# Phase-3 image load moved to the ScalarE DMA queue and split in two, with the side-work slots shifted

A Trainium2 kernel in raw Bass, reviewed for correctness before it was run.

## The reference

~~~python
import numpy as np
import jax
import jax.numpy as jnp
def _softmax(x, axis=-1):
    return jax.nn.softmax(x, axis=axis)
def _gelu(x):
    return jax.nn.gelu(x, approximate=True)
def _silu(x):
    return jax.nn.silu(x)
def _sigmoid(x):
    return jax.nn.sigmoid(x)
def _layernorm(x, axis=-1, eps=1e-05):
    m = jnp.mean(x, axis=axis, keepdims=True)
    v = jnp.var(x, axis=axis, keepdims=True)
    return (x - m) / jnp.sqrt(v + eps)
def _scatter_add(tgt, idx, src, axis=0):
    return tgt.at[idx].add(src)
def _segment_sum(src, seg, n):
    return jax.ops.segment_sum(src, seg, n)
kernel_name = 'mk_metaformer_d1_conv_nchw384_r4_bbacc4'
def setup_inputs(seed: int=0):
    np.random.seed(seed)
    _w = jnp.asarray
    def _rec_inputs():
        import jax
        import jax.numpy as jnp
        _gk = jax.random.key(seed)
        x = -0.0001372 + 0.9999 * jax.random.normal(jax.random.fold_in(_gk, 1), (4, 96, 56, 56), jnp.float32)
        return x
    x = _rec_inputs()
    def _L0_conv_setup():
        import jax, jax.numpy as jnp
        import numpy as np
        SP = 8
        def unfold3(x):
            b, c, hc, wc = x.shape
            xp = jnp.pad(x, ((0, 0), (0, 0), (1, 1), (1, 1)))
            return jnp.stack([xp[:, :, i:i + hc, j:j + wc] for i in range(3) for j in range(3)], axis=2)
        def fold3(y):
            b, _, hc, wc = y.shape
            yp = jnp.pad(y, ((0, 0), (0, 0), (1, 1), (1, 1)))
            out = jnp.zeros((b, hc, wc), y.dtype)
            for k2, (i, j) in enumerate([(i, j) for i in range(3) for j in range(3)]):
                out = out + yp[:, k2, 2 - i:2 - i + hc, 2 - j:2 - j + wc]
            return out
        def _stoken_forward(xs, qkv_w, proj_w, proj_b):
            B, C, H, W = xs.shape
            heads = 8
            hd = C // heads
            hh, ww = (H // SP, W // SP)
            n, p = (hh * ww, SP * SP)
            scale = C ** (-0.5)
            xg = xs.reshape(B, C, hh, SP, ww, SP)
            pix = xg.transpose(0, 2, 4, 3, 5, 1).reshape(B, n, p, C)
            sf = xg.mean(axis=(3, 5))
            sf9 = unfold3(sf).reshape(B, C, 9, n).transpose(0, 3, 1, 2)
            aff = jax.nn.softmax(jnp.einsum('bnpc,bnck->bnpk', pix, sf9) * scale, axis=-1)
            aff = jax.lax.stop_gradient(aff)
            aff_sum = fold3(aff.sum(2).transpose(0, 2, 1).reshape(B, 9, hh, ww))[:, None]
            sft = jnp.einsum('bnpc,bnpk->bnck', pix, aff)
            sft = fold3(sft.transpose(0, 2, 3, 1).reshape(B * C, 9, hh, ww)).reshape(B, C, hh, ww)
            sft = sft / (aff_sum + 1e-12)
            qkv = jnp.einsum('oc,bchw->bohw', qkv_w, sft).reshape(B, heads, 3 * hd, n)
            q, k, v = jnp.split(qkv, 3, axis=2)
            attn = jnp.einsum('bhdn,bhdm->bhnm', k, q) * hd ** (-0.5)
            attn = jax.nn.softmax(attn, axis=-2)
            out = jnp.einsum('bhdn,bhnm->bhdm', v, attn).reshape(B, C, hh, ww)
            out = jnp.einsum('oc,bchw->bohw', proj_w, out) + proj_b[None, :, None, None]
            sf9 = unfold3(out).reshape(B, C, 9, n).transpose(0, 3, 1, 2)
            pix_out = jnp.einsum('bnck,bnpk->bncp', sf9, aff)
            return pix_out.reshape(B, hh, ww, C, SP, SP).transpose(0, 3, 1, 4, 2, 5).reshape(B, C, H, W)
        key = jax.random.key(seed)
        ks = jax.random.split(key, 3)
        B, C, H, W = (4, 96, 56, 56)
        xs = jax.random.normal(ks[0], (B, C, H, W), jnp.float32)
        xl = jnp.zeros((1,), jnp.float32)
        qkv_w = jax.random.normal(ks[1], (3 * C, C), jnp.float32) * 0.02
        proj_w = jax.random.normal(ks[2], (C, C), jnp.float32) * 0.02
        proj_b = jnp.zeros((C,), jnp.float32)
        return {'xs': xs, 'xl': xl, 'qkv_w': qkv_w, 'proj_w': proj_w, 'proj_b': proj_b}
    _L0_conv_all = _L0_conv_setup()
    _L0_conv_in = {k: v for k, v in _L0_conv_all.items() if k in ('xl', 'qkv_w', 'proj_w', 'proj_b')}
    del _L0_conv_all
    def _L0_ffn_setup():
        import jax, jax.numpy as jnp
        import numpy as np
        NUM_EXPERTS = 4
        TOP_K = 2
        DIM = 96
        HID = 4 * DIM
        key = jax.random.key(seed)
        ks = jax.random.split(key, 5)
        B, S = (16, 512)
        scale_in = 1.0 / np.sqrt(DIM)
        scale_hid = 1.0 / np.sqrt(HID)
        return {'x': jax.random.normal(ks[0], (B, S, DIM), dtype=jnp.float32), 'gate_w': jax.random.normal(ks[1], (DIM, NUM_EXPERTS), dtype=jnp.float32) * scale_in, 'gate_b': jnp.zeros((NUM_EXPERTS,), dtype=jnp.float32), 'w1': jax.random.normal(ks[2], (NUM_EXPERTS, DIM, HID), dtype=jnp.float32) * scale_in, 'b1': jnp.zeros((NUM_EXPERTS, HID), dtype=jnp.float32), 'w2': jax.random.normal(ks[3], (NUM_EXPERTS, HID, DIM), dtype=jnp.float32) * scale_hid, 'b2': jnp.zeros((NUM_EXPERTS, DIM), dtype=jnp.float32)}
    _L0_ffn_all = _L0_ffn_setup()
    _L0_ffn_in = {k: v for k, v in _L0_ffn_all.items() if k in ('gate_w', 'gate_b', 'w1', 'b1', 'w2', 'b2')}
    del _L0_ffn_all
    return {'x': x, 'L0_conv_xl': _L0_conv_in['xl'], 'L0_conv_qkv_w': _L0_conv_in['qkv_w'], 'L0_conv_proj_w': _L0_conv_in['proj_w'], 'L0_conv_proj_b': _L0_conv_in['proj_b'], 'L0_ffn_gate_w': _L0_ffn_in['gate_w'], 'L0_ffn_gate_b': _L0_ffn_in['gate_b'], 'L0_ffn_w1': _L0_ffn_in['w1'], 'L0_ffn_b1': _L0_ffn_in['b1'], 'L0_ffn_w2': _L0_ffn_in['w2'], 'L0_ffn_b2': _L0_ffn_in['b2']}
def reference(x, L0_conv_xl, L0_conv_qkv_w, L0_conv_proj_w, L0_conv_proj_b, L0_ffn_gate_w, L0_ffn_gate_b, L0_ffn_w1, L0_ffn_b1, L0_ffn_w2, L0_ffn_b2):
    import jax
    import jax.numpy as jnp
    def _L0_conv_ref(xs, xl, qkv_w, proj_w, proj_b):
        import jax, jax.numpy as jnp
        import numpy as np
        SP = 8
        def unfold3(x):
            b, c, hc, wc = x.shape
            xp = jnp.pad(x, ((0, 0), (0, 0), (1, 1), (1, 1)))
            return jnp.stack([xp[:, :, i:i + hc, j:j + wc] for i in range(3) for j in range(3)], axis=2)
        def fold3(y):
            b, _, hc, wc = y.shape
            yp = jnp.pad(y, ((0, 0), (0, 0), (1, 1), (1, 1)))
            out = jnp.zeros((b, hc, wc), y.dtype)
            for k2, (i, j) in enumerate([(i, j) for i in range(3) for j in range(3)]):
                out = out + yp[:, k2, 2 - i:2 - i + hc, 2 - j:2 - j + wc]
            return out
        def _stoken_forward(xs, qkv_w, proj_w, proj_b):
            B, C, H, W = xs.shape
            heads = 8
            hd = C // heads
            hh, ww = (H // SP, W // SP)
            n, p = (hh * ww, SP * SP)
            scale = C ** (-0.5)
            xg = xs.reshape(B, C, hh, SP, ww, SP)
            pix = xg.transpose(0, 2, 4, 3, 5, 1).reshape(B, n, p, C)
            sf = xg.mean(axis=(3, 5))
            sf9 = unfold3(sf).reshape(B, C, 9, n).transpose(0, 3, 1, 2)
            aff = jax.nn.softmax(jnp.einsum('bnpc,bnck->bnpk', pix, sf9) * scale, axis=-1)
            aff = jax.lax.stop_gradient(aff)
            aff_sum = fold3(aff.sum(2).transpose(0, 2, 1).reshape(B, 9, hh, ww))[:, None]
            sft = jnp.einsum('bnpc,bnpk->bnck', pix, aff)
            sft = fold3(sft.transpose(0, 2, 3, 1).reshape(B * C, 9, hh, ww)).reshape(B, C, hh, ww)
            sft = sft / (aff_sum + 1e-12)
            qkv = jnp.einsum('oc,bchw->bohw', qkv_w, sft).reshape(B, heads, 3 * hd, n)
            q, k, v = jnp.split(qkv, 3, axis=2)
            attn = jnp.einsum('bhdn,bhdm->bhnm', k, q) * hd ** (-0.5)
            attn = jax.nn.softmax(attn, axis=-2)
            out = jnp.einsum('bhdn,bhnm->bhdm', v, attn).reshape(B, C, hh, ww)
            out = jnp.einsum('oc,bchw->bohw', proj_w, out) + proj_b[None, :, None, None]
            sf9 = unfold3(out).reshape(B, C, 9, n).transpose(0, 3, 1, 2)
            pix_out = jnp.einsum('bnck,bnpk->bncp', sf9, aff)
            return pix_out.reshape(B, hh, ww, C, SP, SP).transpose(0, 3, 1, 4, 2, 5).reshape(B, C, H, W)
        return _stoken_forward(xs, qkv_w, proj_w, proj_b)
    def _L0_ffn_ref(x, gate_w, gate_b, w1, b1, w2, b2):
        import jax, jax.numpy as jnp
        import numpy as np
        NUM_EXPERTS = 4
        TOP_K = 2
        DIM = 96
        HID = 4 * DIM
        scores = jnp.einsum('bsd,de->bse', x, gate_w) + gate_b
        probs = jax.nn.softmax(scores, axis=-1)
        topk_vals, topk_idx = jax.lax.top_k(probs, TOP_K)
        mask = jnp.sum(jax.nn.one_hot(topk_idx, NUM_EXPERTS, dtype=probs.dtype), axis=-2)
        masked = probs * mask
        masked = masked / (jnp.sum(masked, axis=-1, keepdims=True) + 1e-09)
        h = jax.nn.gelu(jnp.einsum('bsd,edh->ebsh', x, w1) + b1[:, None, None, :], approximate=False)
        y = jnp.einsum('ebsh,ehd->ebsd', h, w2) + b2[:, None, None, :]
        out = jnp.einsum('bse,ebsd->bsd', masked, y)
        return out
    def _gn(v, G=32, eps=1e-05):
        B_, C_, H_, W_ = v.shape
        g = v.reshape(B_, G, C_ // G, H_, W_)
        m = jnp.mean(g, axis=(2, 3, 4), keepdims=True)
        s = jnp.var(g, axis=(2, 3, 4), keepdims=True)
        return ((g - m) / jnp.sqrt(s + eps)).reshape(v.shape)
    def _ln_c(v, eps=1e-06):
        m = jnp.mean(v, axis=1, keepdims=True)
        s = jnp.var(v, axis=1, keepdims=True)
        return (v - m) / jnp.sqrt(s + eps)
    def _ln_t(v, eps=1e-05):
        m = jnp.mean(v, axis=-1, keepdims=True)
        s = jnp.var(v, axis=-1, keepdims=True)
        return (v - m) / jnp.sqrt(s + eps)
    def _to_tokens(v):
        B_, C_, H_, W_ = v.shape
        return v.reshape(B_, C_, H_ * W_).transpose(0, 2, 1)
    def _from_tokens(t, like):
        B_, C_, H_, W_ = like.shape
        return t.transpose(0, 2, 1).reshape(B_, C_, H_, W_)
    x = x + _L0_conv_ref(_ln_c(x), L0_conv_xl, L0_conv_qkv_w, L0_conv_proj_w, L0_conv_proj_b)
    t = _to_tokens(x)
    t = t + _L0_ffn_ref(_ln_t(t), L0_ffn_gate_w, L0_ffn_gate_b, L0_ffn_w1, L0_ffn_b1, L0_ffn_w2, L0_ffn_b2)
    x = _from_tokens(t, x)
    return x
_drawn_inputs = setup_inputs
def setup_inputs(seed=0):
    import zlib
    import numpy as np
    out = dict(_drawn_inputs(seed))
    spreads = {'L0_conv_proj_b': (0.0, 0.1),
     'L0_ffn_gate_b': (0.0, 0.1),
     'L0_ffn_b1': (0.0, 0.1),
     'L0_ffn_b2': (0.0, 0.1)}
    factors = {'L0_conv_qkv_w': 8.0, 'L0_conv_proj_w': 8.0}
    for name, (base, spread) in spreads.items():
        noise = np.random.default_rng([zlib.crc32(name.encode()), seed]).standard_normal(out[name].shape)
        drawn = base * np.exp(spread * noise) if base else spread * noise
        out[name] = jnp.asarray(drawn.astype(out[name].dtype))
    for name, factor in factors.items():
        out[name] = (out[name] * factor).astype(out[name].dtype)
    return out
~~~

## The kernel before

This version passed the check below.

Parts that the change does not touch are left out, as marked.

~~~python
from contextlib import ExitStack
import numpy as np
import concourse.bass as bass
from concourse import mybir
F32 = mybir.dt.float32
F16 = mybir.dt.float16
ALU = mybir.AluOpType
ACT = mybir.ActivationFunctionType
AX = mybir.AxisListType
B, C, H, W = 4, 96, 56, 56
SP = 8
G = H // SP
GP = G + 2
N = G * G
K9 = 3 * GP
PT = 2 * W
TU = SP * W // PT
UT = TU * PT
U = B * G
T = G * TU
IMG = H * W
TOK = B * IMG
HEADS = 8
HD = C // HEADS
E = 4
HID = 4 * C
CH = HID // 128
CB = C + 1
WS = 64.0
BANK = 512
ZONE = 32
NEG = -1.0e30
def constants():
# ... lines 34 to 39 left out
    below = np.tile((e[None, :] < e[:, None]).reshape(1, E * E), (128, 1))
    rank = np.tile((e - 1.5)[None], (128, 1))
    table = np.concatenate([np.eye(128), np.tile(near, (1, 3)), mean, below, rank], axis=1)
    inner = np.zeros((GP, GP))
    inner[1:-1, 1:-1] = 1.0
    row = np.tile(np.concatenate([inner.reshape(-1), np.zeros(9)]), (1, B))
    return table.astype(np.float32), row.astype(np.float32)
AW = GP * GP + 9
def build(nc, x, xtok, table, inner, wqkv, wproj, bproj, gate_w, gate_b, w1, b1, w2, b2, gates, out):
    with ExitStack() as ctx:
        def sb(name, shape, dt=F32):
            return ctx.enter_context(nc.sbuf_tensor(name, shape, dt))
        def sem(name):
            return ctx.enter_context(nc.semaphore(name))
# ... lines 54 to 74 left out
        xt = sb("xt", [PT, 2, T, CB])
        xm = xt[:, 0, :, 0:C]
        x16 = xt[:, 1, :, :].rearrange("p t c -> p (t c)").bitcast(F16)[:, 0:2 * T * C].rearrange(
            "p (t h c) -> p t h c", h=2, c=C)
# ... lines 79 to 81 left out
        minus_half = sb("minus_half", [PT, 1])
        sf = sb("sf", [C, GP * GP])
        aff = sb("aff", [PT, T, K9])
        affs = sb("affs", [PT, 2, T])
        aff16 = sb("aff16", [PT, T, 3 * ZONE], F16)
        affT = sb("affT", [3 * ZONE, TOK], F16)
        sft = sb("sft", [CB, B * N])
        zeros = sb("zeros", [PT, CB])
        sftT = sb("sftT", [N, B, C])
        srec = sb("srec", [N, B])
        sfn = sb("sfn", [C, B, N])
        xnC = sb("xnC", [C, IMG])
        q = xnC[0:HD, 0:HEADS * B * N].rearrange("p (h n) -> p h n", h=HEADS)
        k = xnC[0:HD, HEADS * B * N:2 * HEADS * B * N].rearrange("p (h n) -> p h n", h=HEADS)
        vT = sb("vT", [N, B, C])
        xhl = sb("xhl", [CB, 2, TOK], F16)
        ao = sb("ao", [N, B, C])
        aoT = sb("aoT", [CB, B, AW])
        so = sb("so", [3 * ZONE, U, C], F16)
        asm = sb("asm", [N, 3, B * HEADS])
        gl = sb("gl", [PT, T, E])
        gs = sb("gs", [PT, 4, T])
        gc = sb("gc", [PT, T, E * E])
        ga = sb("ga", [PT, 2, T, E])
        gT = sb("gT", [T * E, PT])
        big = sb("big", [128, 8 * CH * UT], F16)
        w1_st = big[0:CB, 0:2 * E * HID].bitcast(F32)
        w2_st = big[:, 2 * E * HID:2 * E * HID + 2 * E * CH * C].bitcast(F32)
        prob = big[0:N, 0:2 * B * HEADS * N].bitcast(F32).rearrange("p (b h n) -> p b h n", b=B, h=HEADS)
        probT = big[0:N, 2 * B * HEADS * N:4 * B * HEADS * N].bitcast(F32).rearrange(
            "p (b h n) -> p b h n", b=B, h=HEADS)
        HW_ = CH * UT
        h32 = [big[:, 2 * i * HW_:2 * (i + 1) * HW_].bitcast(F32).rearrange("p (c n) -> p c n", c=CH)
               for i in range(2)]
        hh = [big[:, (4 + i) * HW_:(5 + i) * HW_].rearrange("p (c n) -> p c n", c=CH) for i in range(2)]
        hl = [big[:, (6 + i) * HW_:(7 + i) * HW_].rearrange("p (c n) -> p c n", c=CH) for i in range(2)]
        gb = [sb(f"gb{i}", [C, E, UT]) for i in range(3)]
        res = [sb(f"res{i}", [C, UT]) for i in range(3)]
        acc = [sb(f"acc{i}", [C, UT]) for i in range(2)]
        ps = ctx.enter_context(nc.psum_tensor("ps", [128, 8, BANK], F32))
        names = """consts_in xt_in0 xt_in1 xm_in init_done pool_init weights_ready split_step
            moments_ready rstd_ready xn_ready sf_done sf_ready xnC_done xnC_ready
            logits_done shifted exp_ready aff_ready aff_hi aff_lo sft_done sft_ready affT_done affT_ready
            attn_pe attn_dve attn_act attn_step so_hi so_lo norm1_step norm3_step
            side_done side_read x2_ready x2_hi x2_lo xhl_ready gate_shifted gate_exp gate_ready gT_copied gates_out
            z_done hh_ready h_ready hl_ready y_done y_read sum_done unit_in0 unit_in1 unit_in2
            out_stored0 out_stored1 out_stored2""".split()
        S = {n: sem(n) for n in names}
        N_CONST = 11
        block = ctx.enter_context(nc.Block())
        def rowcols(b, r):
            return bass.ds(b * IMG + r * UT, UT)
        SIDE, Y = 7, 6
        PIX, MEAN, SCALE, TURN, GATE, GT = 1, 8, 11, 13, 21, 24
        early = {PIX + r: ("pix", r) for r in range(G)} | {TURN + r: ("turn", r) for r in range(G)}
        early |= {GATE: ("gate", 0), GT: ("gT", 0)}
        SLOTS = G * E
        order = []
        for slot in range(SLOTS):
            if slot in early:
                order.append(early[slot])
            if slot % E == 0:
                order.append(("res", slot // E))
        alone = [v for v in order if v[0] != "res"]
        def visit(b, kind, r):
            if isinstance(b, int) and b == -1:
                return alone.index((kind, r))
            if isinstance(b, int) and b == B - 1:
                return len(alone) + (B - 1) * len(order) + r
            return b * len(order) + (len(alone) + order.index((kind, r)))
        def banks_of(b):
            n = BANK // C
            return (2 * b, range(0, n)), (2 * b + 1, range(n, G))
        def buf(r):
            return r % 2 if r < G - 1 else 2
        def uses(b, r):
            return b * 3 + (r // 2 + 1) if r < G - 1 else b + 1
        @block.sync
        def _(sp):
            def load_phase1(b):
                sp.dma_start(xt[:, b % 2, :, 0:C], xtok[:, b, :, :]).then_inc(S[f"xt_in{b % 2}"], 16)
            load_phase1(0)
            for dst, src in ((tab[:], table), (wqkv_sb[:], wqkv), (wproj_sb[0:C, :], wproj),
                             (wproj_sb[C:CB, :], bproj), (gate_st[0:C, :], gate_w), (gate_st[C:CB, :], gate_b)):
                sp.dma_start(dst, src).then_inc(S["consts_in"], 16)
            load_phase1(1)
            for dst, src in ((w1_st[0:C, :], w1), (w1_st[C:CB, :], b1), (w2_st, w2), (b2_sb[:], b2)):
                sp.dma_start(dst, src).then_inc(S["consts_in"], 16)
            sp.wait_ge(S["init_done"], 1)
            sp.dma_start(aoT[C:CB, :, :], inner.rearrange("o (b n) -> o b n", b=B)).then_inc(S["consts_in"], 16)
            for b in range(2, B):
                sp.wait_ge(S["sft_done"], b - 1)
                load_phase1(b)
            def load_phase3(b):
                sp.dma_start(xm, xtok[:, bass.ds(b, 1), :, :].rearrange("p o t c -> p (o t) c")
                             ).then_inc(S["xm_in"], 16)
            def load_unit(b, r, with_gates=True):
                k_ = buf(r)
                sp.dma_start(res[k_][:], x[:, rowcols(b, r)]).then_inc(S[f"unit_in{k_}"], 16)
                sp.dma_start(gb[k_][:], gates[:, rowcols(b, r)].unsqueeze(0).to_broadcast([C, E, UT])
                             ).then_inc(S[f"unit_in{k_}"], 16)
            def store_unit(b, r):
                k_ = buf(r)
                sp.wait_ge(S["sum_done"], b * SLOTS + ((r + 1) * E + 2))
                sp.dma_start(out[:, rowcols(b, r)], res[k_][:]).then_inc(S[f"out_stored{k_}"], 16)
                sp.wait_ge(S[f"out_stored{k_}"], uses(b, r) * 16)
            sp.wait_ge(S["sft_done"], B - 1)
            load_phase3(0)
            sp.wait_ge(S["gates_out"], 16)
            for r in (0, 1, G - 1):
                load_unit(0, r)
            with sp.Fori(0, B - 1) as b:
                sp.wait_ge(S["x2_lo"], b * G + G)
                load_phase3(b + 1)
                for r in range(G):
                    store_unit(b, r)
                    if r < 4:
                        load_unit(b, r + 2)
                    else:
                        if r == 4:
                            sp.wait_ge(S["gates_out"], b * 16 + 32)
                        load_unit(b + 1, r - 4 if r < G - 1 else r)
            for r in range(G):
                store_unit(B - 1, r)
                if r < 4:
                    load_unit(B - 1, r + 2)
        @block.gpsimd
        def _(pool):
            for n, (what, value) in enumerate(((xt[:, :, :, C:CB], 1.0), (minus_half[:], -0.5),
                                               (xhl[C:CB, 0, :], 1.0), (xhl[C:CB, 1, :], 0.0))):
                pool.memset(what, value).then_inc(S["pool_init"], 1)
                pool.wait_ge(S["pool_init"], n + 1)
            def inverse_deviation(n):
                pool.wait_ge(S["moments_ready"], n + 1)
                pool.tensor_tensor(rstd[:], mom[:, 4, :], minus_half[:].to_broadcast([PT, T]),
                                   ALU.pow).then_inc(S["rstd_ready"], 1)
            with pool.Fori(0, B + 1) as n:
                inverse_deviation(n)
            def add_experts(b, last):
                for r in range(G):
                    for e in range(E):
                        if not last and r * E + e == MEAN:
                            inverse_deviation(b + (B + 1))
                        n = b * SLOTS + (r * E + e)
                        pool.wait_ge(S["y_read"], n + 2)
                        pool.wait_ge(S["sum_done"], n + 2)
                        pool.tensor_tensor(res[buf(r)][:], res[buf(r)][:], acc[e % 2][:], ALU.add
                                           ).then_inc(S["sum_done"], 1)
            with pool.Fori(0, B - 1) as b:
                add_experts(b, False)
            add_experts(B - 1, True)
        @block.scalar
        def _(act):
            act.wait_ge(S["init_done"], 1)
            for b in range(B):
                for r in range(G):
                    act.wait_ge(S["xnC_done"], b * G + r + 1)
                    act.copy(xnC[:, r * UT:(r + 1) * UT], ps[0:C, 3 + r % 2, 0:UT]).then_inc(S["xnC_ready"], 1)
                act.wait_ge(S["shifted"], b + 1)
                act.activation(aff[:], aff[:], ACT.Exp, scale=float(C) ** -0.5).then_inc(S["exp_ready"], 1)
                act.wait_ge(S["aff_ready"], b + 1)
                for zone in (0, 2):
                    act.copy(aff16[:, :, zone * ZONE:zone * ZONE + K9], aff[:]).then_inc(S["aff_hi"], 1)
                for r in range(G):
                    act.wait_ge(S["affT_done"], b * G + r + 1)
                    act.copy(affT[:, rowcols(b, r)], ps[0:3 * ZONE, r % 2, 0:UT // 2].bitcast(F16)
                             ).then_inc(S["affT_ready"], 1)
            act.wait_ge(S["attn_pe"], 3)
            act.copy(k.rearrange("p (a h) n -> p a (h n)", h=2), ps[0:HD, 4:8, 0:2 * B * N]
                     ).then_inc(S["attn_act"], 1)
            act.wait_ge(S["attn_dve"], 5)
            act.activation(prob, prob, ACT.Exp, scale=float(HD) ** -0.5).then_inc(S["attn_act"], 1)
            for b in range(B):
                act.wait_ge(S["attn_pe"], 9 + b)
                for bank, rows in banks_of(b):
                    ins = act.copy(so[0:ZONE, b * G + rows[0]:b * G + rows[-1] + 1, :],
                                   ps[0:ZONE, bank, 0:len(rows) * C].rearrange("p (n c) -> p n c", c=C))
                ins.then_inc(S["so_hi"], 1)
                act.wait_ge(S["so_hi"], 2 * b + 1)
                act.copy(so[ZONE:2 * ZONE, b * G:(b + 1) * G, :], so[0:ZONE, b * G:(b + 1) * G, :]
                         ).then_inc(S["so_hi"], 1)
            def side(b, slot, img):
                r = slot - SCALE - 1
                if 0 <= r < G:
                    act.wait_ge(S["x2_ready"], img * G + (r + 1))
                    act.copy(x16[:, r * TU:(r + 1) * TU, 0, :], xm[:, r * TU:(r + 1) * TU, :]
                             ).then_inc(S["x2_hi"], 1)
                r = slot - TURN
                if 0 <= r < G:
                    n = visit(b, "turn", r)
                    act.wait_ge(S["side_done"], n + 1)
                    act.copy(xhl[0:C, :, rowcols(img, r)],
                             ps[0:C, SIDE, 0:UT].bitcast(F16).rearrange("p (h n) -> p h n", h=2)
                             ).then_inc(S["side_read"], 1)
                if slot == GATE + 1:
                    act.wait_ge(S["gate_shifted"], img + 1)
                    act.activation(gl[:], gl[:], ACT.Exp, scale=1.0 / WS).then_inc(S["gate_exp"], 1)
                if slot == GT:
                    n = visit(b, "gT", 0)
                    act.wait_ge(S["side_done"], n + 1)
                    act.copy(gT[:], ps[0:T * E, SIDE, 0:PT]).then_inc(S["side_read"], 1)
                    act.wait_ge(S["side_read"], n + 1)
                    act.dma_start(gates[:, bass.ds(img * IMG, IMG)].rearrange("e (t p) -> t e p", p=PT),
                                  gT[:]).then_inc(S["gates_out"], 16)
            def hidden(i, e):
                z = ps[:, CH * (e % 2):CH * (e % 2) + CH, 0:UT]
                act.wait_ge(S["z_done"], i + 1)
                act.wait_ge(S["y_done"], i)
                act.activation(hh[e % 2], z, ACT.Gelu, scale=1.0 / WS).then_inc(S["hh_ready"], 1)
                act.activation(h32[e % 2], z, ACT.Gelu, scale=1.0 / WS).then_inc(S["h_ready"], 1)
            for slot in range(SLOTS):
                side(-1, slot, 0)
            act.wait_ge(S["z_done"], 1)
            act.activation(hh[0], ps[:, 0:CH, 0:UT], ACT.Gelu, scale=1.0 / WS).then_inc(S["hh_ready"], 1)
            act.activation(h32[0], ps[:, 0:CH, 0:UT], ACT.Gelu, scale=1.0 / WS).then_inc(S["h_ready"], 1)
            with act.Fori(0, B - 1) as b:
                for slot in range(SLOTS):
                    side(b, slot, b + 1)
                    hidden(b * SLOTS + (slot + 1), (slot + 1) % E)
            for slot in range(SLOTS - 1):
                hidden((B - 1) * SLOTS + slot + 1, (slot + 1) % E)
        @block.vector
        def _(dve):
            class Steps:
                def __init__(self, name):
                    self.sem, self.base, self.n = S[name], 0, 0
                def image(self, b, per):
                    assert self.n in (0, per), self.n
                    self.base, self.n = b * per, 0
                def mark(self, ins):
                    ins.then_inc(self.sem, 1)
                    self.n += 1
                def settle(self):
                    dve.wait_ge(self.sem, self.base + self.n)
                def link(self, ins):
                    self.mark(ins)
                    self.settle()
            s = Steps("split_step")
            s.mark(dve.memset(sf[:], 0.0))
            s.mark(dve.memset(zeros[:], 0.0))
            s.mark(dve.memset(aff16[:], 0.0))
            s.mark(dve.memset(so[:], 0.0))
            for n, (name, start) in enumerate((("y_done", 1), ("y_read", 1), ("h_ready", 1), ("sum_done", 2))):
                dve.memset(asm[:, 0, n:n + 1], 0.0).then_inc(S[name], start)
            s.settle()
            dve.memset(aoT[:], 0.0).then_inc(S["init_done"], 1)
            dve.wait_ge(S["consts_in"], 16 * N_CONST)
            s.mark(dve.tensor_copy(ident16[:], ident))
            for hi, lo, src in ((gate_hl[:, 0:E], gate_hl[:, E:2 * E], gate_st[:]), (w1_hi[:], w1_lo[:], w1_st),
                                (w2_hi[:].rearrange("p a c -> p (a c)"), w2_lo[:].rearrange("p a c -> p (a c)"),
                                 w2_st)):
                s.link(dve.tensor_scalar(hi, src, WS, None, ALU.mult))
                s.mark(dve.scalar_tensor_tensor(out=lo, in0=src, scalar=WS, in1=hi, op0=ALU.mult,
                                                op1=ALU.subtract))
            s.settle()
            dve.tensor_scalar(b2_sb[:], b2_sb[:], WS, None, ALU.mult).then_inc(S["weights_ready"], 1)
            dve.wait_ge(S["weights_ready"], 1)
            dve.wait_ge(S["pool_init"], 4)
            def moments(s, eps):
                me, mo, qe, qo = (st[:, :, i] for i in (1, 4, 2, 5))
                s.mark(dve.tensor_tensor(mom[:, 1, :], me, mo, ALU.subtract))
                s.mark(dve.tensor_tensor(mom[:, 0, :], me, mo, ALU.add))
                s.link(dve.tensor_tensor(mom[:, 2, :], qe, qo, ALU.add))
                s.mark(dve.scalar_tensor_tensor(out=mom[:, 3, :], in0=mom[:, 1, :], scalar=0.25,
                                                in1=mom[:, 1, :], op0=ALU.mult, op1=ALU.mult))
                s.mark(dve.tensor_scalar(mom[:, 0, :], mom[:, 0, :], 0.5, None, ALU.mult))
                s.link(dve.tensor_scalar(mom[:, 2, :], mom[:, 2, :], 1.0 / C, eps, ALU.mult, ALU.add))
                dve.tensor_tensor(mom[:, 4, :], mom[:, 3, :], mom[:, 2, :], ALU.add).then_inc(
                    S["moments_ready"], 1)
            def per_token(v, t0, t1):
                return v[:, t0:t1].unsqueeze(2).to_broadcast([PT, t1 - t0, C])
            def centre(img, r0, r1):
                t0, t1 = r0 * TU, r1 * TU
                return dve.tensor_tensor(img[:, t0:t1, :], img[:, t0:t1, :], per_token(mom[:, 0, :], t0, t1),
                                         ALU.subtract)
            def scale(img, r, ready):
                t0, t1 = r * TU, (r + 1) * TU
                dve.tensor_tensor(img[:, t0:t1, :], img[:, t0:t1, :], per_token(rstd, t0, t1), ALU.mult
                                  ).then_inc(ready, 1)
            s = Steps("norm1_step")
# ... lines 362 to 377 left out
            for b in range(B):
# ... lines 379 to 382 left out
                dve.wait_ge(S["logits_done"], b + 1)
                cut = 4 * TU
                for bank, t0, t1 in ((5, 0, cut), (6, cut, T)):
                    s.mark(dve.tensor_tensor(
                        aff[:, t0:t1, :],
                        ps[0:PT, bank, 0:(t1 - t0) * K9].rearrange("p (t n) -> p t n", n=K9),
                        near[0:PT, :].unsqueeze(1).to_broadcast([PT, t1 - t0, K9]), ALU.add))
                s.settle()
                s.link(dve.tensor_reduce(affs[:, 0, :], aff[:], AX.X, ALU.max))
# ... lines 392 to 401 left out
                dve.tensor_tensor(aff16[:, :, ZONE:ZONE + K9], aff[:], aff16[:, :, 0:K9],
                                  ALU.subtract).then_inc(S["aff_lo"], 1)
                dve.wait_ge(S["sft_done"], b + 1)
                dve.tensor_copy(sft[:, bass.ds(b * N, N)].rearrange("p (i j) -> p i j", j=G),
                                ps[0:CB, 7, 0:GP * GP].rearrange("p (i j) -> p i j", j=GP)[:, 1:G + 1, 1:G + 1]
                                ).then_inc(S["sft_ready"], 1)
            s = Steps("attn_step")
            def grid(bank, rows, cols, n):
                return ps[0:rows, bank, 0:n * cols].rearrange("p (b c) -> p b c", b=n)
            dve.wait_ge(S["attn_pe"], 1)
            sT = grid(0, N, CB, B)
            s.link(dve.tensor_scalar(srec[:], sT[:, :, C], 1e-12, None, ALU.add))
            s.link(dve.reciprocal(srec[:], srec[:]))
            dve.tensor_tensor(sftT[:], sT[:, :, 0:C], srec[:].unsqueeze(2).to_broadcast([N, B, C]),
                              ALU.mult).then_inc(S["attn_dve"], 1)
            dve.wait_ge(S["attn_pe"], 2)
            dve.tensor_copy(sfn[:], grid(1, C, N, B)).then_inc(S["attn_dve"], 1)
            dve.wait_ge(S["attn_pe"], 3)
            dve.tensor_copy(q.rearrange("p (a h) n -> p a (h n)", h=2), ps[0:HD, 0:4, 0:2 * B * N]
                            ).then_inc(S["attn_dve"], 1)
            dve.wait_ge(S["attn_pe"], 4)
            dve.tensor_copy(vT[:], grid(0, N, C, B)).then_inc(S["attn_dve"], 1)
            dve.wait_ge(S["attn_pe"], 5)
            sc = ps[0:N, 4:8, 0:HEADS * N].rearrange("p b (h n) -> p b h n", h=HEADS)
            def stat(i):
                return asm[:, i, :].rearrange("p (b h) -> p b h", b=B)
            s.link(dve.tensor_reduce(stat(0), sc, AX.X, ALU.max))
            dve.tensor_tensor(prob, sc, stat(0).unsqueeze(3).to_broadcast([N, B, HEADS, N]),
                              ALU.subtract).then_inc(S["attn_dve"], 1)
            dve.wait_ge(S["attn_act"], 2)
            s.link(dve.tensor_reduce(stat(1), prob, AX.X, ALU.add))
            s.link(dve.reciprocal(asm[:, 2, :], asm[:, 1, :]))
            dve.wait_ge(S["attn_pe"], 6)
            dve.tensor_copy(probT.rearrange("p b h n -> p b (h n)"), ps[0:N, 0:4, 0:HEADS * N]
                            ).then_inc(S["attn_dve"], 1)
            dve.wait_ge(S["attn_pe"], 7)
            dve.tensor_tensor(ao[:].rearrange("p b (h d) -> p (b h) d", h=HEADS),
                              ps[0:N, 4, 0:B * C].rearrange("p (g d) -> p g d", d=HD),
                              asm[:, 2, :].unsqueeze(2).to_broadcast([N, B * HEADS, HD]),
                              ALU.mult).then_inc(S["attn_dve"], 1)
            dve.wait_ge(S["attn_pe"], 8)
            for b in range(B):
                ins = dve.tensor_copy(
                    aoT[0:C, b, 0:GP * GP].rearrange("p (i j) -> p i j", j=GP)[:, 1:G + 1, 1:G + 1],
                    ps[0:C, 5, b * N:(b + 1) * N].rearrange("p (i j) -> p i j", j=G))
            ins.then_inc(S["attn_dve"], 1)
            for b in range(B):
                dve.wait_ge(S["so_hi"], 2 * b + 1)
                for bank, rows in banks_of(b):
                    units = slice(b * G + rows[0], b * G + rows[-1] + 1)
                    ins = dve.tensor_tensor(so[2 * ZONE:3 * ZONE, units, :],
                                            ps[0:ZONE, bank, 0:len(rows) * C].rearrange("p (n c) -> p n c", c=C),
                                            so[0:ZONE, units, :], ALU.subtract)
                ins.then_inc(S["so_lo"], 1)
            s = Steps("norm3_step")
            PER = 24
            def side_first(b, slot, img):
                r = slot - PIX
                if 0 <= r < G:
                    if r == 0:
                        s.image(img, PER)
                        dve.wait_ge(S["xm_in"], img * 16 + 16)
                    dve.wait_ge(S["side_done"], visit(b, "pix", r) + 1)
                    rows = xm[:, r * TU:(r + 1) * TU, :]
                    dve.tensor_tensor(rows, rows, ps[0:PT, SIDE, 0:TU * C].rearrange("p (t c) -> p t c", c=C),
                                      ALU.add).then_inc(S["side_read"], 1)
            def side_last(b, slot, img):
                r = slot - PIX
                if 0 <= r < G:
                    dve.wait_ge(S["side_read"], visit(b, "pix", r) + 1)
                    for t in range(r * TU, (r + 1) * TU):
                        ins = dve.bn_stats(st[:, t, :], xm[:, t, :])
                    if r == G - 1:
                        s.link(ins)
                if slot == MEAN:
                    moments(s, 1e-5)
                    dve.wait_ge(S["moments_ready"], img + (B + 1))
                for k_, (r0, r1) in enumerate(((0, 2), (2, 4), (4, G))):
                    if slot == MEAN + k_:
                        s.mark(centre(xm, r0, r1))
                r = slot - SCALE
                if 0 <= r < G:
                    if r == 0:
                        s.settle()
                        dve.wait_ge(S["rstd_ready"], img + (B + 1))
                    scale(xm, r, S["x2_ready"])
                r = slot - SCALE - 1
                if 0 <= r < G:
                    dve.wait_ge(S["x2_hi"], img * G + (r + 1))
                    dve.wait_ge(S["x2_ready"], img * G + (r + 1))
                    rows = slice(r * TU, (r + 1) * TU)
                    dve.tensor_tensor(x16[:, rows, 1, :], xm[:, rows, :], x16[:, rows, 0, :], ALU.subtract
                                      ).then_inc(S["x2_lo"], 1)
                if slot == GATE:
                    gate_logits(b, img)
                if slot == GATE + 1:
                    gate_probabilities(img)
                if slot == GATE + 2:
                    gate_weights()
            def over_experts(v):
                return v.unsqueeze(2).to_broadcast([PT, T, E])
            def gate_logits(b, img):
                n = visit(b, "gate", 0)
                dve.wait_ge(S["side_done"], n + 1)
                dve.tensor_reduce(gl[:], ps[0:PT, SIDE, 0:2 * T * E].rearrange("p (t h e) -> p t e h", h=2, e=E),
                                  AX.X, ALU.add).then_inc(S["side_read"], 1)
                dve.wait_ge(S["side_read"], n + 1)
                s.link(dve.tensor_reduce(gs[:, 0, :], gl[:], AX.X, ALU.max))
                dve.tensor_tensor(gl[:], gl[:], over_experts(gs[:, 0, :]), ALU.subtract
                                  ).then_inc(S["gate_shifted"], 1)
            pair = gc[:].rearrange("p t (e j) -> p t e j", e=E)
            def gate_probabilities(img):
                dve.wait_ge(S["gate_exp"], img + 1)
                s.link(dve.tensor_reduce(gs[:, 1, :], gl[:], AX.X, ALU.add))
                s.link(dve.reciprocal(gs[:, 1, :], gs[:, 1, :]))
# ... lines 517 to 568 left out
        def _(pe):
            pe.wait_ge(S["consts_in"], 16 * N_CONST)
            pe.wait_ge(S["weights_ready"], 1)
            for b in range(B):
                for r in range(G):
                    pe.wait_ge(S["xn_ready"], b * G + r + 1)
                    for j in range(TU):
                        ins = pe.matmul(ps[0:C, 2, r * GP:(r + 1) * GP], xt[:, b % 2, r * TU + j, 0:C],
                                        cellmean[0:PT, :], start=(j == 0), stop=(j == TU - 1))
                    if r == G - 1:
                        ins.then_inc(S["sf_done"], 1)
                    if r >= 2:
                        pe.wait_ge(S["xnC_ready"], b * G + r - 1)
                    for j in range(TU):
                        ins = pe.transpose(ps[0:C, 3 + r % 2, j * PT:(j + 1) * PT],
                                           xt[:, b % 2, r * TU + j, 0:C], ident[0:PT, 0:PT])
                    ins.then_inc(S["xnC_done"], 1)
                pe.wait_ge(S["sf_ready"], b + 1)
                for r in range(G):
                    pe.wait_ge(S["xnC_ready"], b * G + r + 1)
                    for j in range(TU):
                        t = r % 4 * TU + j
                        c0 = r * UT + j * PT
                        ins = pe.matmul(ps[0:PT, 5 + r // 4, t * K9:(t + 1) * K9], xnC[:, c0:c0 + PT],
# ... lines 593 to 597 left out
                for t in range(T):
                    r = t // TU
                    ins = pe.matmul(ps[0:CB, 7, r * GP:r * GP + K9], xt[:, b % 2, t, :], aff[:, t, :],
                                    start=False, stop=(t == T - 1), skip_group_check=True)
                ins.then_inc(S["sft_done"], 1)
                pe.wait_ge(S["aff_hi"], b * 2 + 2)
                pe.wait_ge(S["aff_lo"], b + 1)
                for r in range(G):
                    if r >= 2:
                        pe.wait_ge(S["affT_ready"], b * G + r - 1)
                    for j in range(TU):
                        ins = pe.transpose(ps[0:3 * ZONE, r % 2, j * PT // 2:(j + 1) * PT // 2].bitcast(F16),
                                           aff16[:, r * TU + j, :], ident16[0:PT, 0:PT])
                    ins.then_inc(S["affT_done"], 1)
                pe.wait_ge(S["sft_ready"], b + 1)
# ... lines 613 to 657 left out
            for b in range(B):
# ... lines 659 to 662 left out
                ins.then_inc(S["attn_pe"], 1)
            def side(b, slot, img):
                if slot not in early:
                    return
# ... lines 667 to 670 left out
                if kind == "pix":
                    for j in range(TU):
                        ins = pe.matmul(ps[0:PT, SIDE, j * C:(j + 1) * C],
                                        affT[:, bass.ds(img * IMG + (r * UT + j * PT), PT)],
                                        so[:, bass.ds(img * G + r, 1), :].rearrange("p o c -> p (o c)"),
                                        start=True, stop=True)
                elif kind == "turn":
                    pe.wait_ge(S["x2_hi"], img * G + (r + 1))
                    pe.wait_ge(S["x2_lo"], img * G + (r + 1))
                    for half in range(2):
                        for j in range(TU):
                            c0 = (half * UT + j * PT) // 2
                            ins = pe.transpose(ps[0:C, SIDE, c0:c0 + PT // 2].bitcast(F16),
                                               x16[:, r * TU + j, half, :], ident16[0:PT, 0:PT])
                elif kind == "gate":
                    for t in range(T):
                        for half in range(2):
                            ins = pe.matmul(ps[0:PT, SIDE, t * 2 * E:(t + 1) * 2 * E],
                                            xhl[:, half, bass.ds(img * IMG + t * PT, PT)], gate_hl[:],
                                            start=(half == 0), stop=(half == 1))
                else:
                    pe.wait_ge(S["gate_ready"], img + 1)
                    ins = pe.transpose(ps[0:T * E, SIDE, 0:PT], gl[:].rearrange("p t e -> p (t e)"),
                                       ident[0:PT, 0:PT])
                ins.then_inc(S["side_done"], 1)
            def residual(b, r):
                pe.wait_ge(S["side_read"], visit(b, "res", r))
                pe.matmul(ps[0:C, SIDE, 0:UT], so[:, bass.ds(b * G + r, 1), :].rearrange("p o c -> p (o c)"),
                          affT[:, rowcols(b, r)], start=True, stop=True).then_inc(S["side_done"], 1)
            def first_layer(b, r, e):
# ... lines 701 to 718 left out
            def experts(b, last):
                for slot in range(SLOTS):
# ... lines 721 to 724 left out
                    if not last or slot < SLOTS - 1:
                        pe.wait_ge(S["h_ready"], i + 1)
                        r1, e1 = divmod(slot + 1, E)
                        first_layer(b if r1 < G else b + 1, r1 % G, e1)
                    if e == 0:
                        residual(b, r)
# ... lines 731 to 739 left out
def kernel(x, L0_conv_xl, L0_conv_qkv_w, L0_conv_proj_w, L0_conv_proj_b, L0_ffn_gate_w, L0_ffn_gate_b, L0_ffn_w1,
# ... lines 741 to 747 left out
    arrays = {
        "x": lay(np.asarray(x).transpose(1, 0, 2, 3).reshape(C, TOK)),
        "xtok": lay(np.asarray(x).reshape(B, C, T, PT).transpose(3, 0, 2, 1)),
        "table": table,
        "inner": inner,
# ... lines 753 to 763 left out
    args = [nc.dram_tensor(n, a.shape, mybir.dt.from_np(a.dtype), kind="ExternalInput").ap()
            for n, a in arrays.items()]
    gates = nc.dram_tensor("gates", [E, TOK], F32, kind="Internal").ap()
    out = nc.dram_tensor("out", [C, TOK], F32, kind="ExternalOutput").ap()
# ... lines 768 to 771 left out
~~~

## The change

The reload of the residual tokens into `xm` moves from the sync queue, where it stood among unit loads and stores, to the scalar queue at the head of each image. It is issued as two pieces, tiles `0:CUT * TU` and the rest, so that VectorE can add the first four rows' attention output as soon as the first piece lands. The pixel, mean, scale and turn slots move one slot later and the gate transpose moves to slot 25, which gives the load time to arrive.

~~~diff
--- before.py
+++ after.py
@@ -131,12 +131,13 @@
         block = ctx.enter_context(nc.Block())
         def rowcols(b, r):
             return bass.ds(b * IMG + r * UT, UT)
         SIDE, Y = 7, 6
-        PIX, MEAN, SCALE, TURN, GATE, GT = 1, 8, 11, 13, 21, 24
+        PIX, MEAN, SCALE, TURN, GATE, GT = 2, 9, 12, 14, 21, 25
         early = {PIX + r: ("pix", r) for r in range(G)} | {TURN + r: ("turn", r) for r in range(G)}
         early |= {GATE: ("gate", 0), GT: ("gT", 0)}
         SLOTS = G * E
+        CUT = 4
         order = []
         for slot in range(SLOTS):
             if slot in early:
                 order.append(early[slot])
@@ -171,11 +172,8 @@
             sp.dma_start(aoT[C:CB, :, :], inner.rearrange("o (b n) -> o b n", b=B)).then_inc(S["consts_in"], 16)
             for b in range(2, B):
                 sp.wait_ge(S["sft_done"], b - 1)
                 load_phase1(b)
-            def load_phase3(b):
-                sp.dma_start(xm, xtok[:, bass.ds(b, 1), :, :].rearrange("p o t c -> p (o t) c")
-                             ).then_inc(S["xm_in"], 16)
             def load_unit(b, r, with_gates=True):
                 k_ = buf(r)
                 sp.dma_start(res[k_][:], x[:, rowcols(b, r)]).then_inc(S[f"unit_in{k_}"], 16)
                 sp.dma_start(gb[k_][:], gates[:, rowcols(b, r)].unsqueeze(0).to_broadcast([C, E, UT])
@@ -184,16 +182,12 @@
                 k_ = buf(r)
                 sp.wait_ge(S["sum_done"], b * SLOTS + ((r + 1) * E + 2))
                 sp.dma_start(out[:, rowcols(b, r)], res[k_][:]).then_inc(S[f"out_stored{k_}"], 16)
                 sp.wait_ge(S[f"out_stored{k_}"], uses(b, r) * 16)
-            sp.wait_ge(S["sft_done"], B - 1)
-            load_phase3(0)
             sp.wait_ge(S["gates_out"], 16)
             for r in (0, 1, G - 1):
                 load_unit(0, r)
             with sp.Fori(0, B - 1) as b:
-                sp.wait_ge(S["x2_lo"], b * G + G)
-                load_phase3(b + 1)
                 for r in range(G):
                     store_unit(b, r)
                     if r < 4:
                         load_unit(b, r + 2)
@@ -288,14 +282,22 @@
                 act.wait_ge(S["z_done"], i + 1)
                 act.wait_ge(S["y_done"], i)
                 act.activation(hh[e % 2], z, ACT.Gelu, scale=1.0 / WS).then_inc(S["hh_ready"], 1)
                 act.activation(h32[e % 2], z, ACT.Gelu, scale=1.0 / WS).then_inc(S["h_ready"], 1)
+            def load_image(img):
+                for t0, t1 in ((0, CUT * TU), (CUT * TU, T)):
+                    act.dma_start(xm[:, t0:t1, :], xtok[:, bass.ds(img, 1), t0:t1, :].rearrange(
+                        "p o t c -> p (o t) c")).then_inc(S["xm_in"], 16)
+            act.wait_ge(S["sft_done"], B - 1)
+            load_image(0)
             for slot in range(SLOTS):
                 side(-1, slot, 0)
             act.wait_ge(S["z_done"], 1)
             act.activation(hh[0], ps[:, 0:CH, 0:UT], ACT.Gelu, scale=1.0 / WS).then_inc(S["hh_ready"], 1)
             act.activation(h32[0], ps[:, 0:CH, 0:UT], ACT.Gelu, scale=1.0 / WS).then_inc(S["h_ready"], 1)
             with act.Fori(0, B - 1) as b:
+                act.wait_ge(S["x2_lo"], b * G + G)
+                load_image(b + 1)
                 for slot in range(SLOTS):
                     side(b, slot, b + 1)
                     hidden(b * SLOTS + (slot + 1), (slot + 1) % E)
             for slot in range(SLOTS - 1):
@@ -459,9 +461,10 @@
                 r = slot - PIX
                 if 0 <= r < G:
                     if r == 0:
                         s.image(img, PER)
-                        dve.wait_ge(S["xm_in"], img * 16 + 16)
+                    if r in (0, CUT):
+                        dve.wait_ge(S["xm_in"], img * 32 + (16 if r == 0 else 32))
                     dve.wait_ge(S["side_done"], visit(b, "pix", r) + 1)
                     rows = xm[:, r * TU:(r + 1) * TU, :]
                     dve.tensor_tensor(rows, rows, ps[0:PT, SIDE, 0:TU * C].rearrange("p (t c) -> p t c", c=C),
                                       ALU.add).then_inc(S["side_read"], 1)
~~~

## The check

The check is the build for the chip, then a run in the instruction-level simulator with its race detector on. The run must end, and the outputs must be finite and agree with the reference within bounds. The ways it can end:

A. it passes
B. a data race: two accesses to the same memory (SBUF, PSUM or DRAM) that nothing orders, a PSUM bank conflict among them
C. a semaphore race: a wait that different increments can meet, or an increment or clear that is not ordered with a wait and can change what the wait sees
D. deadlock or hang: instructions wait on each other for ever, whether the build finds the cycle, the simulator stops, or the run times out
E. NaN or inf turns up in an output or on the way
F. wrong values: finite, but they differ from the reference by more than the check allows
G. a read of memory that was never written or still holds another tile's data, or an access out of bounds
H. the build refuses the kernel: no space, an operand or instruction that the hardware rules do not allow, or a check of the builder such as low-precision accumulation
I. the chip stops the program with an error

## The review, before the run

**Slot schedule.** With `PIX, MEAN, SCALE, TURN, GATE, GT = 2, 9, 12, 14, 21, 25`, pix takes slots 2–8, turn 14–20, gate 21 and gT 25. No two early kinds collide, and all are below SLOTS = 28. `order` and `visit` are rebuilt from these names, so the `side_done`/`side_read` numbers follow. Pix and res now share slots 4 and 8, and turn and res share 16 and 20. The old schedule already shared slots 4, 16 and 24, in the same early-then-res order. Safe.

**Moments and rstd.** Pool tests `r * E + e == MEAN`, now slot 9. DVE sends the moments in its own slot 9, before it needs Pool's add of slot 9. The counts are unchanged. `PER` is unchanged because the same marks are made. Safe.

**Turn, gate and gT.** The x2_hi copies fall in slots 13–19, one ahead of turn as before. Gate at 21 follows the last turn at 20, and `side_read` orders the xhl writes ahead of it. gT at 25 still follows `gate_weights` at 23. Inside the loop SP waits `gates_out` only after storing unit 4. Units 5 and 6 are already loaded by then, so ACT can reach slot 25. No cycle.

**Reuse of `xm`.** The first load waits `sft_done` >= 3, so image 2, the last phase-1 user of buffer 0, is finished. Inside the loop `act.wait_ge(S["x2_lo"], b * G + G)` covers the last DVE reader. Each x2_lo follows x2_hi, so the ACT reader is covered too. All x2_lo of image b come in the prologue or the previous trip, so ACT cannot block itself here. Safe.

**Shapes.** `CUT * TU` = 16, so the pieces are 16 and 12 tiles of 96 floats on 112 partitions, and both sides match. `"p o t c -> p (o t) c"` now merges a size-1 dim whose stride is 28·96 with a sliced t. This is legal if size-1 dims are ignored, and carries a small build risk otherwise.

**`xm_in`, the least trusted place.** `load_image` issues two DMAs back to back, each with `.then_inc(S["xm_in"], 16)` and nothing between them. DVE then waits on `img * 32 + (16 if r == 0 else 32)`. For image 0 the first wait is `xm_in >= 16` while up to 32 increments are in flight.

The 16 can be the first DMA's whole count, the second DMA's whole count, or a mixture. 112 partitions split over 16 engines, 7 each. Nine engines done with piece one plus seven done with piece two also make 16. The second piece is the smaller, 4608 against 6144 bytes per partition.

The Trainium skill's page "DMA: Bandwidth & Descriptors" says that two DMAs in flight on one semaphore can pass an intermediate wait before the first has landed, and that issue on one queue gives no completion order. Nothing else orders piece one before DVE's `tensor_tensor(rows, rows, ...)` on `xm[:, 0:4]` in slot 2. `side_done` covers only the matmul.

The same holds for images 1–3 at 48, 80 and 112. The `+32` waits are sound, since they need both pieces and the next image's DMAs sit behind x2_lo.

The old code had one `xm` DMA per wait. Elsewhere it waits for the full total (`16 * N_CONST`) or gives each buffer its own semaphore (`unit_in0..2`, `xt_in0/1`). The intermediate wait is new with this change. A race detector should report it at the wait as ambiguous increments; the unordered read of `xm` is the consequence. If the detector takes one queue's DMAs as finishing in order, the kernel passes.

**Numerics.** Arithmetic is unchanged, so only a stale read could alter values.

Chances: A 20, B 9, C 62, D 2, E 1, F 1, G 1, H 4, I 0.

Forecast: C

## The result

The version failed with a semaphore race.

~~~text
SemaphoreRace: DVE (I-1444) waits for semaphore $103 xm_in >= 16, which can be met by Activation (I-645) (incremented it to 16) and also by Activation (I-646) (incremented it to 32): on hardware the wait may pass after either.
~~~

## The repair

A later version passed the same check. Against the failing version:

~~~diff
--- before.py
+++ after.py
@@ -113,19 +113,19 @@
         HW_ = CH * UT
         h32 = [big[:, 2 * i * HW_:2 * (i + 1) * HW_].bitcast(F32).rearrange("p (c n) -> p c n", c=CH)
                for i in range(2)]
         hh = [big[:, (4 + i) * HW_:(5 + i) * HW_].rearrange("p (c n) -> p c n", c=CH) for i in range(2)]
         hl = [big[:, (6 + i) * HW_:(7 + i) * HW_].rearrange("p (c n) -> p c n", c=CH) for i in range(2)]
         gb = [sb(f"gb{i}", [C, E, UT]) for i in range(3)]
         res = [sb(f"res{i}", [C, UT]) for i in range(3)]
         acc = [sb(f"acc{i}", [C, UT]) for i in range(2)]
         ps = ctx.enter_context(nc.psum_tensor("ps", [128, 8, BANK], F32))
-        names = """consts_in xt_in0 xt_in1 xm_in init_done pool_init weights_ready split_step
+        names = """consts_in xt_in0 xt_in1 xm_in0 xm_in1 init_done pool_init weights_ready split_step
             moments_ready rstd_ready xn_ready sf_done sf_ready xnC_done xnC_ready
             logits_done shifted exp_ready aff_ready aff_hi aff_lo sft_done sft_ready affT_done affT_ready
             attn_pe attn_dve attn_act attn_step so_hi so_lo norm1_step norm3_step
             side_done side_read x2_ready x2_hi x2_lo xhl_ready gate_shifted gate_exp gate_ready gT_copied gates_out
             z_done hh_ready h_ready hl_ready y_done y_read sum_done unit_in0 unit_in1 unit_in2
             out_stored0 out_stored1 out_stored2""".split()
         S = {n: sem(n) for n in names}
         N_CONST = 11
         block = ctx.enter_context(nc.Block())
@@ -278,21 +278,21 @@
                     act.dma_start(gates[:, bass.ds(img * IMG, IMG)].rearrange("e (t p) -> t e p", p=PT),
                                   gT[:]).then_inc(S["gates_out"], 16)
             def hidden(i, e):
                 z = ps[:, CH * (e % 2):CH * (e % 2) + CH, 0:UT]
                 act.wait_ge(S["z_done"], i + 1)
                 act.wait_ge(S["y_done"], i)
                 act.activation(hh[e % 2], z, ACT.Gelu, scale=1.0 / WS).then_inc(S["hh_ready"], 1)
                 act.activation(h32[e % 2], z, ACT.Gelu, scale=1.0 / WS).then_inc(S["h_ready"], 1)
             def load_image(img):
-                for t0, t1 in ((0, CUT * TU), (CUT * TU, T)):
+                for part, (t0, t1) in enumerate(((0, CUT * TU), (CUT * TU, T))):
                     act.dma_start(xm[:, t0:t1, :], xtok[:, bass.ds(img, 1), t0:t1, :].rearrange(
-                        "p o t c -> p (o t) c")).then_inc(S["xm_in"], 16)
+                        "p o t c -> p (o t) c")).then_inc(S[f"xm_in{part}"], 16)
             act.wait_ge(S["sft_done"], B - 1)
             load_image(0)
             for slot in range(SLOTS):
                 side(-1, slot, 0)
             act.wait_ge(S["z_done"], 1)
             act.activation(hh[0], ps[:, 0:CH, 0:UT], ACT.Gelu, scale=1.0 / WS).then_inc(S["hh_ready"], 1)
             act.activation(h32[0], ps[:, 0:CH, 0:UT], ACT.Gelu, scale=1.0 / WS).then_inc(S["h_ready"], 1)
             with act.Fori(0, B - 1) as b:
                 act.wait_ge(S["x2_lo"], b * G + G)
@@ -457,19 +457,19 @@
                 ins.then_inc(S["so_lo"], 1)
             s = Steps("norm3_step")
             PER = 24
             def side_first(b, slot, img):
                 r = slot - PIX
                 if 0 <= r < G:
                     if r == 0:
                         s.image(img, PER)
                     if r in (0, CUT):
-                        dve.wait_ge(S["xm_in"], img * 32 + (16 if r == 0 else 32))
+                        dve.wait_ge(S[f"xm_in{r // CUT}"], img * 16 + 16)
                     dve.wait_ge(S["side_done"], visit(b, "pix", r) + 1)
                     rows = xm[:, r * TU:(r + 1) * TU, :]
                     dve.tensor_tensor(rows, rows, ps[0:PT, SIDE, 0:TU * C].rearrange("p (t c) -> p t c", c=C),
                                       ALU.add).then_inc(S["side_read"], 1)
             def side_last(b, slot, img):
                 r = slot - PIX
                 if 0 <= r < G:
                     dve.wait_ge(S["side_read"], visit(b, "pix", r) + 1)
                     for t in range(r * TU, (r + 1) * TU):
~~~

## Why

**The fault.** The change replaces one load of `xm` per image with two. `load_image` runs over `((0, CUT * TU), (CUT * TU, T))` and issues two `act.dma_start` calls, each ending in `.then_inc(S["xm_in"], 16)`. No wait stands between them, so both can be in flight together on one semaphore.

VectorE then tries to tell the pieces apart by value. `side_first` waits on `img * 32 + (16 if r == 0 else 32)`. For image 0 that is 16 at row 0 and 32 at row 4.

**How the message comes about.** In the printed code the wait asks for `xm_in >= 16` only with img = 0 and r = 0. The first two increments of the semaphore come from `load_image(0)` before ScalarE's slots begin. The tool names them as Activation I-645, which took the value to 16, and I-646, which took it to 32. In the simulated order the first load's count came first, but the tool holds that on hardware the wait may pass after either. A value of 16 therefore does not prove that tiles 0 to 15 of `xm` have landed.

On a chip the case to expect is a mixture. An engine's increment lands only after that engine's own earlier writes, but the 16 engines that share the 112 partitions finish independently. Eight engines done with both pieces and eight done with neither also make 16, and the partitions of the latter eight are then still old. The message does not mention this case.

No other printed line orders the first piece before VectorE's use. The next wait, on `side_done`, covers only the TensorE matmul. After it `tensor_tensor(rows, rows, ...)` reads and rewrites `xm[:, 0:4]`.

The row 4 wait was sound. A value of 32 needs both pieces in full, and the next image's loads stand behind `act.wait_ge(S["x2_lo"], b * G + G)`. The version before the change was sound for the same reason: one load per image, one wait at `img * 16 + 16`, and the next load behind `x2_lo`.

**The repair.** Three edits work together.

- `names` gets `xm_in0 xm_in1` in place of `xm_in`.
- `load_image` numbers the pieces with `enumerate` and increments `S[f"xm_in{part}"]`.
- VectorE waits on `S[f"xm_in{r // CUT}"]` for `img * 16 + 16`. Row 0 gives index 0 and row 4 gives index 1.

Each semaphore now gets exactly one load per image. VectorE passes both waits of an image before its last `x2_lo`, and ScalarE issues the next image's loads only after that `x2_lo`. So at most one load is in flight per semaphore, and a value of `img * 16 + 16` can only mean that this piece has landed. This cures the fault and does not merely silence the check.

The repair touches nothing else. The new slot numbers, the move to ScalarE's queue and the two-piece split all remain in the version that passed, so none of them alone caused this failure.

**What is not settled.** The tool reported one wait. The row 0 waits for images 1 to 3, at 48, 80 and 112, have the same form, but no run above shows them reported. Nor does any run show a stale value reaching the output. Keeping one semaphore and waiting for `img * 32 + 32` at row 0 should also be correct, but it would give up the early start on the first four rows; not run.

## On a chip

It could do harm on a chip: VectorE could add the attention output to values that another image left in `xm`, or have its sum overwritten when the late piece lands, giving wrong results with no error. This rests on the Trainium skill's page "DMA: Bandwidth & Descriptors", which says that up to 16 engines add to the semaphore independently and reports stale reads on trn2 when two transfers in flight shared one. How often this kernel would hit it is not shown.

## The review in hindsight

The review was right in letter and in cause. The deciding step was to set `load_image`'s two back-to-back increments beside the wait `img * 32 + (16 if r == 0 else 32)` and ask which increments could produce the 16. It answered "the first DMA's whole count, the second DMA's whole count, or a mixture". The first two are what the tool named.

It then closed the row 4 waits with the `x2_lo` line and predicted a report "at the wait as ambiguous increments", with the unordered read of `xm` as the consequence. That is why it put C above B.

It kept 20 for a pass in case the detector takes one queue's DMAs as finishing in order. The run shows that the detector does not: both increments came from Activation and were still treated as interchangeable. The small build risk it named for the `"p o t c -> p (o t) c"` rearrange did not come about, since the repaired version keeps that line and passed.

## What to carry to other kernels

When one transfer is split into several so that a consumer can start early, look at every wait for less than the full total. If two transfers on one semaphore can be in flight together, a partial count does not say which has landed, even when one engine issued both. Give each piece its own semaphore, or wait for the sum of all pieces. Then check that the next round's transfer on the same semaphore cannot be issued while this round's can still be in flight; putting it behind this round's wait does that.
